# A change to a kernel

A Trainium2 kernel in Tile for eight cores. Each change is traced through the code before it is run; then its result is given, and at the end why.

## The inputs

From the reference program:

~~~python
kernel_name = 'mk_macaron_d1_jaxref_r4_fb561a'
~~~

The reference program's inputs, by name, type and shape, before any split over the cores:

~~~text
L0_attn_x: bfloat16 [8, 1024, 256]
L0_attn_w_qkv: bfloat16 [768, 256]
L0_attn_w_proj: bfloat16 [256, 256]
L0_attn_b_proj: bfloat16 [256]
L0_ffn_gate_w: bfloat16 [16, 256]
L0_ffn_gate_b: bfloat16 [16]
L0_ffn_We1: bfloat16 [16, 256, 128]
L0_ffn_be1: bfloat16 [16, 128]
L0_ffn_We2: bfloat16 [16, 128, 256]
L0_ffn_be2: bfloat16 [16, 256]
L0_ffn_We3: bfloat16 [16, 256, 128]
L0_ffn_be3: bfloat16 [16, 128]
L0_ffn_ws1: bfloat16 [256, 256]
L0_ffn_bs1: bfloat16 [256]
L0_ffn_ws2: bfloat16 [256, 256]
L0_ffn_bs2: bfloat16 [256]
L0_ffn_ws3: bfloat16 [256, 256]
L0_ffn_bs3: bfloat16 [256]
~~~

## The kernel

This version passes the check below.

~~~python
import concourse.bass as bass
import concourse.tile as tile
from concourse import mybir
from concourse.masks import make_identity
from concourse.kernels.custom_comms.mesh import tile_mesh_allgather_device
F32 = mybir.dt.float32
BF = mybir.dt.bfloat16
U32 = mybir.dt.uint32
ALU = mybir.AluOpType
ACTF = mybir.ActivationFunctionType
AX = mybir.AxisListType
P = 128
NT = 4
E = 16
C = 256
HT = NT * P
GROUPS = [list(range(8))]
def input_shard_spec():
    return {"L0_attn_x": (("core_a", "core_b"), "hbm", None)}
def flat(ap):
    return ap.rearrange("p a d -> p (a d)")
def kernel(tc, ins, outs):
    nc = tc.nc
    out = outs[0]
    x_in = ins["L0_attn_x"]
    from contextlib import ExitStack
    SYNC = mybir.DependencyInfo(mybir.DependencyClass.Sync, mybir.DependencyReason.DATA)
    ORDER = mybir.DependencyInfo(mybir.DependencyClass.NoSync, mybir.DependencyReason.DATA)
    with ExitStack() as ctx:
        cst = ctx.enter_context(tc.tile_pool(name="cst", bufs=1))
        wk = ctx.enter_context(tc.tile_pool(name="wk", bufs=2))
        sm = ctx.enter_context(tc.tile_pool(name="sm", bufs=2))
        hp = ctx.enter_context(tc.tile_pool(name="hp", bufs=4))
        up = ctx.enter_context(tc.tile_pool(name="up", bufs=22))
        ps_h = ctx.enter_context(tc.tile_pool(name="ps_h", bufs=3, space=bass.MemoryType.PSUM))
        ps_g = ctx.enter_context(tc.tile_pool(name="ps_g", bufs=1, space=bass.MemoryType.PSUM))
        ps_y = ctx.enter_context(tc.tile_pool(name="ps_y", bufs=2, space=bass.MemoryType.PSUM))
        ps_m = ctx.enter_context(tc.tile_pool(name="ps_m", bufs=2, space=bass.MemoryType.PSUM))
        dr = ctx.enter_context(tc.tile_pool(name="dr", bufs=2, space=bass.MemoryType.DRAM))
        xv = x_in.rearrange("b (p j) d -> p b (j d)", j=NT)
        xb = cst.tile([P, 2, NT, C], BF, name="xb")
        nc.sync.dma_start(out=flat(xb[:, 0, :, :]), in_=xv[:, 0, :])
        act0 = cst.tile([P, 1], F32, name="act0")
        nc.vector.memset(act0[:], 0.0)
        nc.scalar.activation(act0[:], act0[:], ACTF.Silu)
        gw_r = cst.tile([E, C], BF, name="gw_r")
        nc.scalar.dma_start(out=gw_r[:], in_=ins["L0_ffn_gate_w"][:, :])
        b_r = cst.tile([36, P], BF, name="b_r")
        nc.scalar.dma_start(out=b_r[0:16, :], in_=ins["L0_ffn_be1"][:, :])
        nc.scalar.dma_start(out=b_r[16:32, :], in_=ins["L0_ffn_be3"][:, :])
        nc.scalar.dma_start(out=b_r[32:34, :], in_=ins["L0_ffn_bs1"][:].rearrange("(m p) -> m p", m=2))
        nc.scalar.dma_start(out=b_r[34:36, :], in_=ins["L0_ffn_bs3"][:].rearrange("(m p) -> m p", m=2))
        bs2r = cst.tile([1, 2, C], BF, name="bs2r")
        nc.scalar.dma_start(out=bs2r[:], in_=ins["L0_ffn_bs2"][:].rearrange("(a o d) -> a o d", a=1, o=1).to_broadcast([1, 2, C]))
        gb = cst.tile([P, E], BF, name="gb")
        nc.scalar.dma_start(out=gb[:], in_=ins["L0_ffn_gate_b"][:].rearrange("(o e) -> o e", o=1).to_broadcast([P, E]))
        ws1 = cst.tile([P, 2, 256], BF, name="ws1")
        ws3 = cst.tile([P, 2, 256], BF, name="ws3")
        ws2 = cst.tile([P, 2, 256], BF, name="ws2")
        nc.sync.dma_start(out=ws1[:], in_=ins["L0_ffn_ws1"][:, :].rearrange("(p c) i -> p c i", c=2))
        nc.sync.dma_start(out=ws3[:], in_=ins["L0_ffn_ws3"][:, :].rearrange("(p c) i -> p c i", c=2))
        we1 = cst.tile([P, E, 2, P], BF, name="we1")
        we3 = cst.tile([P, E, 2, P], BF, name="we3")
        we2 = cst.tile([P, E, C], BF, name="we2")
        G = 4
        def load_h(g):
            sl = slice(g * G, (g + 1) * G)
            nc.sync.dma_start(
                out=we1[:, sl].rearrange("p e c i -> p e (c i)"),
                in_=ins["L0_ffn_We1"][sl].rearrange("e (p c) i -> p e (c i)", c=2),
            )
            nc.sync.dma_start(
                out=we3[:, sl].rearrange("p e c i -> p e (c i)"),
                in_=ins["L0_ffn_We3"][sl].rearrange("e (p c) i -> p e (c i)", c=2),
            )
        def load_y(g):
            sl = slice(g * G, (g + 1) * G)
            nc.sync.dma_start(out=we2[:, sl, :], in_=ins["L0_ffn_We2"][sl].rearrange("e p d -> p e d"))
        load_h(0)
        nc.sync.dma_start(out=flat(xb[:, 1, :, :]), in_=xv[:, 1, :])
        load_h(1)
        nc.sync.dma_start(out=ws2[:], in_=ins["L0_ffn_ws2"][:, :].rearrange("(m p) d -> p m d", m=2))
        load_y(0)
        load_h(2)
        load_y(1)
        load_h(3)
        load_y(2)
        load_y(3)
        be2r = cst.tile([64, C], BF, name="be2r")
        nc.scalar.dma_start(
            out=be2r[:],
            in_=ins["L0_ffn_be2"][:, :].rearrange("e (o d) -> e o d", o=1).to_broadcast([E, 4, C]),
        )
        bpr = cst.tile([1, 2, C], BF, name="bpr")
        nc.scalar.dma_start(out=bpr[:], in_=ins["L0_attn_b_proj"][:].rearrange("(a o d) -> a o d", a=1, o=1).to_broadcast([1, 2, C]))
        wq_r = cst.tile([P, 6, C], BF, name="wq_r")
        nc.sync.dma_start(out=wq_r[:], in_=ins["L0_attn_w_qkv"][:, :].rearrange("(o p) c -> p o c", p=P))
        wp_r = cst.tile([P, 2, C], BF, name="wp_r")
        nc.sync.dma_start(out=wp_r[:], in_=ins["L0_attn_w_proj"][:, :].rearrange("(o p) c -> p o c", p=P))
        eps_t = cst.tile([P, 2], F32, name="eps_t")
        nc.gpsimd.memset(eps_t[:], 1e-5)
        mhalf = cst.tile([P, 2], F32, name="mhalf")
        nc.gpsimd.memset(mhalf[:], -0.5)
        ident = cst.tile([P, P], BF, name="ident")
        make_identity(nc, ident[:])
        iota16 = cst.tile([P, E], F32, name="iota16")
        nc.gpsimd.iota(iota16[:], pattern=[[1, E]], base=0, channel_multiplier=0, allow_small_or_imprecise_dtypes=True)
        ones = cst.tile([1, P], BF, name="ones")
        nc.gpsimd.memset(ones[:], 1.0)
        vv = cst.tile([P, 2, NT, 2, 129], BF, name="vv")
        nc.gpsimd.memset(vv[:, :, :, :, 128:129].rearrange("p h j c o -> p (h j c) o"), 1.0)
        ltm = cst.tile([P, 4, 4], F32, name="ltm")
        nc.gpsimd.memset(ltm[:], 0.0)
        for g in range(1, 4):
            nc.gpsimd.memset(ltm[:, g, 0:g], 1e-30)
        warm = cst.tile([P, HT], BF, name="warm")
        nc.vector.memset(warm[:], 0.0)
        wps = ps_h.tile([P, HT], F32, tag="h", name="wps")
        for _ in range(10):
            nc.tensor.matmul(wps[:], lhsT=warm[:, 0:P], rhs=warm[:], start=True, stop=True)
        gwT = cst.tile([P, 2, E], BF, name="gwT")
        bT = cst.tile([P, 36], F32, name="bT")
        def small_weights():
            pt = ps_m.tile([P, 4, P], BF, tag="m", name="pt")
            for c in range(2):
                nc.tensor.transpose(pt[:, 0, c * E : (c + 1) * E], gw_r[:, c::2], ident[0:E, 0:E])
            nc.tensor.transpose(pt[:, 1, 0:36], b_r[:], ident[0:36, 0:36])
            nc.vector.tensor_copy(gwT[:], pt[:, 0, 0 : 2 * E].rearrange("p (c e) -> p c e", c=2))
            nc.vector.tensor_copy(bT[:], pt[:, 1, 0:36])
        be2m = cst.tile([64, 4, C], BF, name="be2m")
        bm = cst.tile([P, 8, 16], F32, name="bm")
        def late_constants():
            mask4 = cst.tile([64, 4], F32, name="mask4")
            nc.vector.tensor_reduce(
                mask4[:], ident[0:64, 0:64].rearrange("p (e j) -> p j e", j=4), axis=AX.X, op=ALU.add
            )
            for j in range(NT):
                nc.vector.tensor_scalar(be2m[:, j, :], be2r[:], mask4[:, j : j + 1], None, op0=ALU.mult)
            nc.vector.tensor_reduce(
                bm[:, :, 0:1], ident[:].rearrange("p (h e) -> p h e", e=16), axis=AX.X, op=ALU.add
            )
            nc.vector.tensor_copy(bm[:, :, 1:16], bm[:, :, 0:1].to_broadcast([P, 8, 15]))
        wqT = cst.tile([P, 2, 768], BF, name="wqT")
        wpT = cst.tile([P, 2, C], BF, name="wpT")
        def attn_weights():
            for c in range(2):
                for half in range(2):
                    pw = ps_m.tile([P, 4, P], BF, tag="m", name="pw")
                    for k in range(3):
                        nc.tensor.transpose(pw[:, k, :], wq_r[:, 3 * half + k, c::2], ident[:])
                    nc.scalar.copy(wqT[:, c, half * 384 : (half + 1) * 384], pw[:, 0:3, :].rearrange("p a b -> p (a b)"))
                pw = ps_m.tile([P, 4, P], BF, tag="m", name="pw")
                for k in range(2):
                    nc.tensor.transpose(pw[:, k, :], wp_r[:, k, c * P : (c + 1) * P], ident[:])
                nc.scalar.copy(wpT[:, c, :], pw[:, 0:2, :].rearrange("p a b -> p (a b)"))
        def layernorm(src):
            tT = wk.tile([P, 2, HT], BF, tag="hT", name="hT", bufs=4)
            for b in range(2):
                st = sm.tile([P, 2, 6], F32, tag="st", name="st", bufs=4)
                mv = sm.tile([P, 2, 2], F32, tag="mv", name="mv", bufs=4)
                ve = sm.tile([P, 2], F32, tag="ve", name="ve", bufs=4)
                rs = sm.tile([P, 2], F32, tag="rs", name="rs", bufs=4)
                hi = wk.tile([P, 2, C], BF, tag="hi", name="hi", bufs=4)
                for i in range(2):
                    nc.vector.bn_stats(st[:, i, :], src[:, 2 * b + i, :])
                    nc.vector.bn_aggr(mv[:, i, :], st[:, i, :])
                nc.gpsimd.tensor_tensor(ve[:], mv[:, :, 1], eps_t[:], op=ALU.add)
                nc.gpsimd.tensor_tensor(rs[:], ve[:], mhalf[:], op=ALU.pow)
                for i in range(2):
                    nc.vector.tensor_scalar(
                        hi[:, i, :], src[:, 2 * b + i, :], mv[:, i, 0:1], rs[:, i : i + 1], op0=ALU.subtract, op1=ALU.mult
                    )
                pp = ps_m.tile([P, 2, 2, P], BF, tag="m", name="pp")
                for i in range(2):
                    for c in range(2):
                        nc.tensor.transpose(pp[:, c, i, :], hi[:, i, c::2], ident[:])
                dst = tT[:, :, 2 * b * P : (2 * b + 2) * P]
                src_ps = pp[:].rearrange("p c i t -> p c (i t)")
                if b == 0:
                    nc.scalar.copy(dst, src_ps)
                else:
                    last = nc.vector.tensor_copy(dst, src_ps)
            return tT, last
        sh = [P, NT, E]
        def T(shape, name, dt=F32):
            return sm.tile(shape, dt, tag=name, name=name)
        def gate(hT):
            pg = ps_g.tile([P, NT, E], F32, tag="g", name="pg")
            for j in range(NT):
                for c in range(2):
                    nc.tensor.matmul(
                        pg[:, j, :], lhsT=hT[:, c, j * P : (j + 1) * P], rhs=gwT[:, c, :], start=(c == 0), stop=(c == 1)
                    )
            mx = T([P, NT, 1], "mx")
            nc.vector.tensor_reduce(mx[:], pg[:], axis=AX.X, op=ALU.max)
            lg = T(sh, "lg")
            nc.vector.tensor_tensor(lg[:], pg[:], mx[:].to_broadcast(sh), op=ALU.subtract)
            ex = T(sh, "ex")
            th = T(sh, "th")
            nc.scalar.activation(th[:], lg[:], ACTF.Tanh, scale=0.5)
            rd = T(sh, "rd")
            nc.vector.tensor_scalar(rd[:], th[:], -1.0, 1.0, op0=ALU.mult, op1=ALU.add)
            nc.vector.reciprocal(rd[:], rd[:])
            nc.vector.scalar_tensor_tensor(ex[:], th[:], 1.0, rd[:], op0=ALU.add, op1=ALU.mult)
            su = T([P, NT, 1], "su")
            nc.vector.tensor_reduce(su[:], ex[:], axis=AX.X, op=ALU.add)
            nc.vector.reciprocal(su[:], su[:])
            pr = T(sh, "pr")
            nc.vector.tensor_tensor(pr[:], ex[:], su[:].to_broadcast(sh), op=ALU.mult)
            sc = T(sh, "sc")
            nc.vector.tensor_tensor(
                sc[:], pr[:], gb[:].rearrange("p (o e) -> p o e", o=1).to_broadcast(sh), op=ALU.add
            )
            v = sc[:].rearrange("p j (q two) -> p (j q) two", two=2)
            m = T([P, NT * 4, 2], "m2")
            s = T([P, NT * 4, 2], "s2")
            nc.vector.tensor_tensor(flat(m[:]), v[:, :, 0], v[:, :, 1], op=ALU.max)
            nc.vector.tensor_tensor(flat(s[:]), v[:, :, 0], v[:, :, 1], op=ALU.add)
            gs = T([P, NT, 4], "gs")
            g2 = T([P, NT * 4], "g2")
            nc.vector.tensor_tensor(flat(gs[:]), m[:, :, 0], m[:, :, 1], op=ALU.add)
            nc.vector.tensor_tensor(g2[:], s[:, :, 0], s[:, :, 1], op=ALU.max)
            nc.vector.tensor_tensor(flat(gs[:]), flat(gs[:]), g2[:], op=ALU.max)
            sh4 = [P, NT, 4, 4]
            other = gs[:].rearrange("p j (o g) -> p j o g", o=1).to_broadcast(sh4)
            mine = gs[:].rearrange("p j (g o) -> p j g o", o=1).to_broadcast(sh4)
            gt = T(sh4, "gt")
            nc.vector.tensor_tensor(gt[:], mine, other, op=ALU.subtract)
            nc.vector.tensor_tensor(
                gt[:], gt[:], ltm[:].rearrange("p (o a) b -> p o a b", o=1).to_broadcast(sh4), op=ALU.is_lt
            )
            rk = T([P, NT, 4, 1], "rk")
            nc.vector.tensor_reduce(rk[:], gt[:], axis=AX.X, op=ALU.add)
            nc.vector.tensor_scalar(rk[:], rk[:], 1.5, -1e30, op0=ALU.is_gt, op1=ALU.mult)
            nc.vector.tensor_tensor(
                sc[:].rearrange("p j (g e) -> p j g e", g=4),
                sc[:].rearrange("p j (g e) -> p j g e", g=4),
                rk[:].to_broadcast(sh4),
                op=ALU.add,
            )
            v8 = T([P, NT, 8], "v8")
            i8 = T([P, NT, 8], "i8", U32)
            for j in range(NT):
                nc.vector.max_with_indices(v8[:, j, :], i8[:, j, :], sc[:, j, :])
            oh = T([P, 2, NT, E], "oh")
            nc.vector.tensor_tensor(
                oh[:],
                iota16[:].rearrange("p (a o e) -> p a o e", a=1, o=1).to_broadcast([P, 2, NT, E]),
                i8[:, :, 0:2].rearrange("p j (k o) -> p k j o", o=1).to_broadcast([P, 2, NT, E]),
                op=ALU.is_equal,
            )
            nc.vector.tensor_tensor(oh[:, 0, :, :], oh[:, 0, :, :], oh[:, 1, :, :], op=ALU.add)
            cm = T([P, E, NT], "cm", BF)
            nc.vector.tensor_tensor(cm[:].rearrange("p e j -> p j e"), oh[:, 0, :, :], pr[:], op=ALU.mult)
            pc = ps_g.tile([64, P], BF, tag="g", name="pc")
            nc.tensor.transpose(pc[:], flat(cm[:]), ident[:])
            cT = sm.tile([64, P], BF, tag="cT", name="cT", bufs=4)
            nc.vector.tensor_copy(cT[:], pc[:])
            cd = dr.tile([64, P], BF, tag="cd", name="cd")
            nc.sync.dma_start(out=cd[:], in_=cT[:])
            cb = wk.tile([P, E, HT], BF, tag="cb", name="cb")
            cdf = cd[:].rearrange("a b -> (a b)").rearrange("(o f) -> o f", o=1)
            cbs = []
            for g in range(4):
                i = nc.sync.dma_start(
                    out=flat(cb[:, 4 * g : 4 * g + 4, :]),
                    in_=cdf[:, g * 4 * HT : (g + 1) * 4 * HT].to_broadcast([P, 4 * HT]),
                )
                cbs.append(i)
            return cT, cb, cbs
        EXCH = 7
        UNITS = [("s", 0), ("s", 1)] + [("e", e) for e in range(E)]
        def unit_u(n, hT, after=None):
            kind, e = UNITS[n]
            p1 = ps_h.tile([P, HT], F32, tag="h", name="p1")
            p3 = ps_h.tile([P, HT], F32, tag="h", name="p3")
            for c in range(2):
                w = we1[:, e, c, :] if kind == "e" else ws1[:, c, e * P : (e + 1) * P]
                nc.tensor.matmul(p1[:], lhsT=w, rhs=hT[:, c, :], start=(c == 0), stop=(c == 1))
            for c in range(2):
                w = we3[:, e, c, :] if kind == "e" else ws3[:, c, e * P : (e + 1) * P]
                nc.tensor.matmul(p3[:], lhsT=w, rhs=hT[:, c, :], start=(c == 0), stop=(c == 1))
            col = e if kind == "e" else 32 + e
            col3 = 16 + e if kind == "e" else 34 + e
            s = hp.tile([P, HT], BF, tag="s", name="s")
            nc.scalar.activation(s[:], p1[:], ACTF.Silu, bias=bT[:, col : col + 1])
            u = up.tile([P, HT], BF, tag="u", name="u")
            if n % 2 == 1:
                t3 = hp.tile([P, HT], BF, tag="t3", name="t3")
                nc.scalar.activation(t3[:], p3[:], ACTF.Identity, bias=bT[:, col3 : col3 + 1])
                i = nc.vector.tensor_tensor(u[:], t3[:], s[:], op=ALU.mult)
            else:
                i = nc.vector.scalar_tensor_tensor(u[:], p3[:], bT[:, col3 : col3 + 1], s[:], op0=ALU.add, op1=ALU.mult)
            if after is not None:
                tc.add_manual_dep(i.ins, after.ins.name, ORDER, reason="the exchanged sums come first")
            return u
        def unit_c(n, u, cb):
            kind, e = UNITS[n]
            if kind == "e":
                nc.vector.tensor_tensor(u[:], u[:], cb[:, e, :], op=ALU.mult)
        def w2(n):
            kind, e = UNITS[n]
            return we2[:, e, :] if kind == "e" else ws2[:, e, :]
        def experts(hT, cT, cb, after=None):
            py = []
            for b in range(2):
                t = ps_y.tile([P, 2, C], F32, tag="y", name="py")
                nc.tensor.matmul(
                    flat(t[:]), lhsT=ones[:], rhs=flat(bs2r[:]), start=True, stop=False, skip_group_check=True
                )
                py.append(t)
            for n in range(len(UNITS)):
                u = unit_u(n, hT, after if n >= EXCH else None)
                unit_c(n, u, cb)
                for j in range(NT):
                    nc.tensor.matmul(
                        py[j // 2][:, j % 2, :], lhsT=u[:, j * P : (j + 1) * P], rhs=w2(n), start=False, stop=False, skip_group_check=True
                    )
            for j in range(NT):
                nc.tensor.matmul(
                    py[j // 2][:, j % 2, :], lhsT=cT[:], rhs=be2m[:, j, :], start=False, stop=True, skip_group_check=True
                )
            return py
        def residual(dst, py, src, b):
            nc.vector.scalar_tensor_tensor(
                flat(dst[:, 2 * b : 2 * b + 2, :]), flat(py[:]), 0.5, flat(src[:, 2 * b : 2 * b + 2, :]), op0=ALU.mult, op1=ALU.add
            )
        pid = nc.vector.partition_id()
        pair = pid // 2
        eps = 1.1920928955078125e-07
        bmf = flat(bm[:])
        def attention(h, x2, x3):
            nT, _ = layernorm(x2)
            for j in range(NT):
                pk = ps_m.tile([P, 512], F32, tag="m", name="pk")
                for k in range(2):
                    nc.tensor.matmul(pk[:], lhsT=nT[:, k, j * P : (j + 1) * P], rhs=wqT[:, k, 256:768], start=(k == 0), stop=(k == 1))
                kk = hp.tile([P, 256], BF, tag="kk", name="kk")
                nc.scalar.activation(kk[:], pk[:, 0:256], ACTF.Relu)
                nc.vector.tensor_copy(vv[:, h, j, :, 0:128], pk[:, 256:512].rearrange("p (c d) -> p c d", c=2))
                if j == 0:
                    kks = []
                kks.append(kk)
            cs = sm.tile([P, 2, 17], F32, tag="cs", name="cs")
            for c in range(2):
                pcx = ps_m.tile([P, 129], F32, tag="m", name="pcx")
                for j in range(NT):
                    nc.tensor.matmul(
                        pcx[:], lhsT=kks[j][:, c * P : (c + 1) * P], rhs=vv[:, h, j, c, :], start=(j == 0), stop=(j == NT - 1)
                    )
                pm = sm.tile([P, 8, 16], F32, tag="pm", name="pm")
                nc.vector.tensor_tensor(flat(pm[:]), pcx[:, 0:128], bmf, op=ALU.mult)
                nc.vector.tensor_reduce(cs[:, c, 0:16], pm[:].rearrange("p h d -> p d h"), axis=AX.X, op=ALU.add)
                cs_ins = nc.vector.tensor_copy(cs[:, c, 16:17], pcx[:, 128:129])
            allc = cst.tile([P, 4, 68], F32, name=f"allc{h}")
            tile_mesh_allgather_device(tc, allc[:].rearrange("p q (r f) -> p (q r) f", r=2), flat(cs[:]), "R p f -> S p R f", replica_groups=GROUPS)
            qT = wk.tile([P, 2, HT], BF, tag="qT", name="qT")
            for c in range(2):
                pq = ps_m.tile([P, HT], F32, tag="m", name="pq")
                for k in range(2):
                    nc.tensor.matmul(pq[:], lhsT=wqT[:, k, c * P : (c + 1) * P], rhs=nT[:, k, :], start=(k == 0), stop=(k == 1))
                nc.scalar.activation(qT[:, c, :], pq[:], ACTF.Relu)
            ct = sm.tile([P, 2, 17], F32, tag="ct", name="ct")
            ct_ins = nc.vector.tensor_tensor(
                flat(ct[:]),
                allc[:, bass.ds(pair, 1), 0:34].rearrange("p o f -> p (o f)"),
                allc[:, bass.ds(pair, 1), 34:68].rearrange("p o f -> p (o f)"),
                op=ALU.add,
            )
            cx = wk.tile([P, 2, P], BF, tag="cx", name="cx")
            kx = wk.tile([P, 2, 8], BF, tag="kx", name="kx")
            for c in range(2):
                nc.vector.tensor_scalar(kx[:, c, :], bm[:, :, 0], ct[:, c, 16:17], None, op0=ALU.mult)
                nc.vector.tensor_tensor(
                    cx[:, c, :].rearrange("p (h d) -> p h d", d=16),
                    bm[:],
                    ct[:, c : c + 1, 0:16].to_broadcast([P, 8, 16]),
                    op=ALU.mult,
                )
            for b in range(2):
                pz = ps_m.tile([P, 2, 16], F32, tag="m", name="pz")
                po = ps_m.tile([P, 2, C], F32, tag="m", name="po")
                for i in range(2):
                    j = 2 * b + i
                    for c in range(2):
                        nc.tensor.matmul(
                            pz[:, i, c * 8 : c * 8 + 8], lhsT=qT[:, c, j * P : (j + 1) * P], rhs=kx[:, c, :], start=True, stop=True
                        )
                for i in range(2):
                    j = 2 * b + i
                    for c in range(2):
                        o_ins = nc.tensor.matmul(
                            po[:, i, c * P : (c + 1) * P], lhsT=qT[:, c, j * P : (j + 1) * P], rhs=cx[:, c, :], start=True, stop=True
                        )
                z = sm.tile([P, 32, 1], F32, tag="z", name="z")
                zf = flat(z[:])
                nc.vector.tensor_scalar(zf, flat(pz[:]), eps, None, op0=ALU.add)
                nc.vector.reciprocal(zf, zf)
                at = wk.tile([P, 2, C], BF, tag="at", name="at")
                nc.vector.tensor_tensor(
                    at[:].rearrange("p a (g d) -> p (a g) d", d=16),
                    po[:].rearrange("p a (g d) -> p (a g) d", d=16),
                    z[:].to_broadcast([P, 32, 16]),
                    op=ALU.mult,
                )
                pa = ps_m.tile([P, 2, 2, P], BF, tag="m", name="pa")
                for i in range(2):
                    for c in range(2):
                        nc.tensor.transpose(pa[:, c, i, :], at[:, i, c * P : (c + 1) * P], ident[:])
                aT = wk.tile([P, 2, 2, P], BF, tag="aT", name="aT")
                nc.scalar.copy(aT[:].rearrange("p c i t -> p (c i t)"), pa[:].rearrange("p c i t -> p (c i t)"))
                pp = ps_m.tile([P, 2, C], F32, tag="m", name="pp")
                nc.tensor.matmul(
                    flat(pp[:]), lhsT=ones[:], rhs=flat(bpr[:]), start=True, stop=False, skip_group_check=True
                )
                for i in range(2):
                    for c in range(2):
                        nc.tensor.matmul(
                            pp[:, i, :], lhsT=aT[:, c, i, :], rhs=wpT[:, c, :], start=False, stop=(c == 1), skip_group_check=True
                        )
                nc.vector.tensor_tensor(
                    flat(x3[:, 2 * b : 2 * b + 2, :]), flat(x2[:, 2 * b : 2 * b + 2, :]), flat(pp[:]), op=ALU.add
                )
            return ct_ins, cs_ins
        ov = out.rearrange("(q b) (h p j) d -> b h p q j d", b=2, h=2, j=NT)
        def send(b, j0, j1, xo, after=()):
            n = (j1 - j0) * C
            every = cst.tile([P, 4, 2, n], BF, name=f"every{b}{j0}")
            tile_mesh_allgather_device(
                tc, every[:].rearrange("p q h f -> p (q h) f"), xo, "R p f -> S p R f", replica_groups=GROUPS, stream=f"o{b}{j0}"
            )
            for h, eng in ((0, nc.sync), (1, nc.sync if after else nc.scalar)):
                if j1 - j0 == NT:
                    dst = ov[b, h].rearrange("p q j d -> p q (j d)")
                    src = every[:, :, h, :]
                else:
                    for j in range(j0, j1):
                        eng.dma_start(out=ov[b, h, :, :, j, :], in_=every[:, :, h, (j - j0) * C : (j - j0 + 1) * C])
                    continue
                i = eng.dma_start(out=dst, in_=src)
                for a in after:
                    tc.add_manual_dep(i.ins, a.ins.name, ORDER, reason="the gate weights go first")
        small_weights()
        hT0, last = layernorm(xb[:, 0])
        cT0, cb0, _ = gate(hT0)
        with tc.issue_after(last.ins):
            late_constants()
            hT1, _ = layernorm(xb[:, 1])
            cT1, cb1, _ = gate(hT1)
            attn_weights()
        x2 = [cst.tile([P, NT, C], F32, name=f"x2_{h}") for h in range(2)]
        x3 = [cst.tile([P, NT, C], F32, name=f"x3_{h}") for h in range(2)]
        st1 = [(hT0, cT0, cb0), (hT1, cT1, cb1)]
        st2 = []
        ct_ins = None
        for h in range(2):
            py = experts(*st1[h], after=ct_ins)
            for b in range(2):
                residual(x2[h], py[b], xb[:, h], b)
            ct_ins, cs_ins = attention(h, x2[h], x3[h])
            if h == 1:
                for i in cbs[2:]:
                    tc.add_manual_dep(i.ins, cs_ins.ins.name, SYNC, reason="exchange first")
            hT, _ = layernorm(x3[h])
            cT, cb, cbs = gate(hT)
            st2.append((hT, cT, cb))
        py = experts(*st2[0], after=ct_ins)
        xo = wk.tile([P, NT, C], BF, tag="xo", name="xo0")
        for b in range(2):
            residual(xo, py[b], x3[0], b)
        send(0, 0, NT, flat(xo[:]), after=cbs)
        hT, cT, cb = st2[1]
        us = []
        for n in range(len(UNITS)):
            u = unit_u(n, hT)
            unit_c(n, u, cb)
            us.append(u)
        xo = wk.tile([P, NT, C], BF, tag="xo", name="xo1")
        for j in range(NT):
            t = ps_y.tile([P, C], F32, tag="y", name="pyl")
            nc.tensor.matmul(t[:], lhsT=ones[:], rhs=bs2r[:, 0, :], start=True, stop=False)
            for n in range(len(UNITS)):
                nc.tensor.matmul(t[:], lhsT=us[n][:, j * P : (j + 1) * P], rhs=w2(n), start=False, stop=False)
            nc.tensor.matmul(t[:], lhsT=cT[:], rhs=be2m[:, j, :], start=False, stop=True)
            nc.vector.scalar_tensor_tensor(xo[:, j, :], t[:], 0.5, x3[1][:, j, :], op0=ALU.mult, op1=ALU.add)
            send(1, j, j + 1, xo[:, j, :])
~~~

## The check

Each version is built for the chip and then run in the instruction-level simulator with its race detector on. The run must end, and the outputs must be finite and agree with the reference within bounds. A version can fail by a data race, a semaphore race, a deadlock, NaN or inf, wrong values, a read of memory that it has not written, or a refusal by the build. The simulator fills memory that was never written with NaN and refuses most reads of bytes that still belong to an earlier tile. Tile gives a tile its slot at its first write; tiles of one tag take their slots in the order in which the code first writes them, while other ready work may be reordered; a deadlock over slots is found when the kernel is built. The race detector takes semaphore waits and drains, with what follows from them, as order. Queue order serves between TensorE's matmuls and transposes, except in the row-tile case below; on another engine it does not order a compute instruction's write after an earlier compute instruction's read, whatever the distance. It also counts as data races, when nothing orders them, two engines on one PSUM bank and 32-partition quadrant, reads included; two matmuls from different row tiles of one tiling mode into one bank and quadrant; and two Pool instructions in which different Q7 cores both read or both write the same 16 partitions, the cores being counted from each operand's start partition. A wait on an engine's compute instruction covers its earlier compute instructions. Most reads of SBUF or PSUM bytes last written under another tensor's name are refused, padding included.

## Change 1, to the kernel above

~~~diff
--- before.py
+++ after.py
@@ -3,6 +3,8 @@
 from concourse import mybir
 from concourse.masks import make_identity
 from concourse.kernels.custom_comms.mesh import tile_mesh_allgather_device
+from concourse.libnrt import PhysicalAddress
+from concourse.replica_groups import get_dma_mask_from_physical, logical_to_physical_core_id
 F32 = mybir.dt.float32
 BF = mybir.dt.bfloat16
 U32 = mybir.dt.uint32
@@ -426,9 +428,24 @@
         def send(b, j0, j1, xo, after=()):
             n = (j1 - j0) * C
             every = cst.tile([P, 4, 2, n], BF, name=f"every{b}{j0}")
-            tile_mesh_allgather_device(
-                tc, every[:].rearrange("p q h f -> p (q h) f"), xo, "R p f -> S p R f", replica_groups=GROUPS, stream=f"o{b}{j0}"
-            )
+            with tc.collective(replica_groups=GROUPS, shared_outs=[every[:]], sems=1, stream=f"o{b}{j0}") as cc:
+                (recv,) = cc.sems
+                for arm in tc.SwitchCoreId([mybir.EngineType.Pool], n=128):
+                    rank = arm.logical % 8
+                    first = arm.logical - rank
+                    dst = logical_to_physical_core_id(first)
+                    pa = PhysicalAddress.from_phys(dst)
+                    masks = [get_dma_mask_from_physical(logical_to_physical_core_id(first + r), dst) for r in range(8)]
+                    cc.remote_dma(
+                        every[:, rank // 2, rank % 2, :],
+                        xo,
+                        remote_sem=recv,
+                        pid=pa.pnc,
+                        routing_id=pa.rid,
+                        dma_engine_mask=masks[rank],
+                    )
+                    if rank == 0:
+                        cc.wait_inc(recv, sum(m.bit_count() for m in masks), acquire=[every[:]])
             for h, eng in ((0, nc.sync), (1, nc.sync if after else nc.scalar)):
                 if j1 - j0 == NT:
                     dst = ov[b, h].rearrange("p q j d -> p q (j d)")
~~~

### Trace

1. Hunk by hunk.
 - Hunk 1 imports `PhysicalAddress`, `get_dma_mask_from_physical` and `logical_to_physical_core_id`. It touches no memory.
 - Hunk 2 replaces the library all-gather inside `send` with a hand-built collective. It touches the tile `every{b}{j0}` (bf16, `[128, 4, 2, n]`), the source `xo`, one semaphore `recv` per call, and the Pool queue through `SwitchCoreId([Pool], n=128)`. Streams `o{b}{j0}` keep their names. The output DMAs after it are unchanged. No PSUM bank or pool tag changes.

2. How many calls, and of what size? `send(0, 0, NT, ...)` has n = 4·256 = 1024, so `every00` is 128 × 8 × 1024 bf16, 16 KiB per partition. The last loop calls `send(1, j, j + 1, xo[:, j, :])` for j = 0..3, with n = 256 and 4 KiB each. These tiles existed before the change under the same names and sizes, so SBUF space does not grow.

3. Do shapes agree? `every[:, rank // 2, rank % 2, :]` is `[128, n]`. In the first call `flat(xo[:])` is `[128, 1024]`; in the later ones `xo[:, j, :]` is `[128, 256]`. Both sides are bf16, so the DMA casts nothing. Partitions come from dim 0, and every later dim steps along the row. The shape question closes on these slices.

4. Is the slot index the one the output expects? The old form flattened q and h to R = 2q + h. The new form uses q = rank // 2 and h = rank % 2. Rank 0 lands at (0, 0), rank 3 at (1, 1), rank 7 at (3, 1). The output reads `every[:, :, h, :]` against `ov[b, h]`, whose q axis has 4 entries. The placement is the same, so whatever arrives is in the correct slot.

5. Where does each arm send? With logical ids 0..7, `rank = arm.logical % 8` gives 0..7 and `first = arm.logical - rank` gives 0 each time.
 - Arm 0: dst = physical(0), writes `every[:, 0, 0, :]` on core 0.
 - Arm 3: dst = physical(0), writes `every[:, 1, 1, :]` on core 0.
 - Arm 7: dst = physical(0), writes `every[:, 3, 1, :]` on core 0.
 The variable `dst` is computed from `first`, never from a loop over r. Each arm contains a single `cc.remote_dma`. The `for r in range(8)` list builds masks only; it issues nothing. So eight transfers in all, and every one ends on the first core of the group. This is a gather to one core, where the old spec `"R p f -> S p R f"` filled a copy on every S.

6. Is the count on `recv` right for core 0? `masks[r]` is the mask for source r to dst, and arm r passes `masks[rank]`. The wait is for the sum of the bit counts of all eight. If each engine in a mask posts one increment, the total equals the wait exactly. The Trainium skill's page on DMA: Bandwidth & Descriptors says each participating engine's last descriptor posts a strongly ordered increment after that engine's data, and that only the full count means all data landed. The wait asks for the full total, so no partial set of senders can meet it. Whether `remote_dma` pads to 16 lies in unseen code. One semaphore per call and one wait value leave no second increment group to confuse with it, as far as the printed lines show.

7. Could `xo` be overwritten while a remote DMA still reads it? Tag `xo` has bufs 2 in `wk`, and only `xo0` and `xo1` are made. Each takes its own slot. Within `xo1` the j slices are disjoint: j = 0 covers columns 0..255 and j = 3 covers 768..1023. Nothing writes a slice after it is sent, so the source side closes.

8. Is core 0's read of `every` ordered? `cc.wait_inc(recv, ..., acquire=[every[:]])` runs in arm 0 and acquires the whole tile; the output DMAs come after it as readers of a tile listed in `shared_outs`. On core 0 the data has landed before the copies out.

9. What happens on cores 1..7? The guard is `if rank == 0:`, so they have no wait. The output code following the switch has no guard by core:
 `for h, eng in ((0, nc.sync), ...)` then `i = eng.dma_start(out=dst, in_=src)` with `src = every[:, :, h, :]`, and for single j `eng.dma_start(out=ov[b, h, :, :, j, :], in_=every[:, :, h, ...])`.
 Core 5 therefore copies its own `every00` to its own `out`. Who wrote the bytes of `every00` on core 5? By step 5 its own DMA went to core 0, as did all others. No memset touches `every`. Its `cst` slot (bufs=1, unique name) is never shared with another tag, so no earlier tile's data is there either; the bytes are simply never written.

10. Could an earlier local write or a shared output close this? Even core 5's own block `every[:, 2, 1, :]` is not written locally. `outs[0]` is a plain output of shape (8, 1024, 256), and each core runs the same copies over all of it: `ov` spans q = 0..3, b, h and j. Nothing shown says that `out` is checked on core 0 alone; `input_shard_spec` speaks only of an input. If the check looked only at core 0's copy, step 8 would make it right; the printed lines do not settle that.

11. How would it show? Never-written memory holds NaN. These DMAs copy bf16 bytes and compute nothing, so seven cores carry NaN from `every` into all of their `out`. The bytes belong to no earlier tile, so the refusal over stale data does not apply. The same event may be reported as a read of memory never written, which is the near rival.

12. Remaining places. Five collectives replace five, each with one semaphore, so the semaphores of a core are not pressed. The Pool queue gains the switch arms, whose neighbours are DMA issues rather than compute sharing partitions. No crossbar transpose runs in this kernel, so the skill's hang warning about transposes beside remote writes has no second party here. Waits exist only on core 0, and its eight senders all issue, so no cycle appears.

13. Weighing: index placement, wait total and source lifetime hold for core 0. The fault certain on every schedule is that cores 1..7 copy unwritten `every` into their outputs. Forecast: NaN in the outputs of the cores other than rank 0, with an unwritten-read report as second choice, and a pass only if core 0's output alone counts.

Verdict before the run: it produces NaN or inf (chance of passing: 30 in 100).

### Result

The version read memory that it had not written, or went out of bounds.

~~~text
concourse.bass_interp.WorkerFailure: Worker process crashed during simulation: 2 (exit code 1), 3 (exit code 1), 4 (exit code 1), 5 (exit code 1), 6 (exit code 1), 7 (exit code 1), 8 (exit code 1)
Worker 2 raised RuntimeError: Attempt to read data for sbuf tensor every00_1906 (id: 359) accessed memory that's uninitialized
(The other workers' errors are in this exception's `raised`, and on stderr.)
~~~

## Trying a fix

Step 9 found this fault: tensor every00_1906 is the `every00` of `send(0, 0, NT, ...)`, read unwritten in worker 2. Workers 2 to 8 are likely cores 1 to 7. Each arm must send to all eight cores, and every core must announce its own count.

~~~diff
--- before.py
+++ after.py
@@ -434,17 +434,17 @@
                     rank = arm.logical % 8
                     first = arm.logical - rank
-                    dst = logical_to_physical_core_id(first)
-                    pa = PhysicalAddress.from_phys(dst)
-                    masks = [get_dma_mask_from_physical(logical_to_physical_core_id(first + r), dst) for r in range(8)]
-                    cc.remote_dma(
-                        every[:, rank // 2, rank % 2, :],
-                        xo,
-                        remote_sem=recv,
-                        pid=pa.pnc,
-                        routing_id=pa.rid,
-                        dma_engine_mask=masks[rank],
-                    )
-                    if rank == 0:
-                        cc.wait_inc(recv, sum(m.bit_count() for m in masks), acquire=[every[:]])
+                    phys = [logical_to_physical_core_id(first + r) for r in range(8)]
+                    for dst in phys:
+                        pa = PhysicalAddress.from_phys(dst)
+                        cc.remote_dma(
+                            every[:, rank // 2, rank % 2, :],
+                            xo,
+                            remote_sem=recv,
+                            pid=pa.pnc,
+                            routing_id=pa.rid,
+                            dma_engine_mask=get_dma_mask_from_physical(phys[rank], dst),
+                        )
+                    masks = [get_dma_mask_from_physical(src, phys[rank]) for src in phys]
+                    cc.wait_inc(recv, sum(m.bit_count() for m in masks), acquire=[every[:]])
             for h, eng in ((0, nc.sync), (1, nc.sync if after else nc.scalar)):
                 if j1 - j0 == NT:
~~~

Eight senders now fill all eight blocks of `every` on each core, in all five calls, and each core's output copies wait for the sum of the masks directed at it. The risks are a receive total that differs between cores, a mask whose bit count is not the increment, and eight sends per arm on the Pool queue. The count formula is the one already used for core 0, so a pass is likely. Chance of passing: 77 in 100.

The patched version passed the check.

The run confirms that eight sends per arm fill `every` in all five calls and that each core's announced sum of mask bits is reached; it was not run on a chip. The patch cures the fault and gives up the gather to one core, while keeping the hand-built collective. "Each arm must send to all eight cores" is too strong: what is needed is that each core which runs the copies has all of its `every` written; guarding the copies by core was not tried.

## Why change 1 failed

The deciding rule, that an output DMA may not read SBUF memory that was never written, comes from the message and the check; the missing writer on seven cores comes from the code. The old all-gather, `"R p f -> S p R f"`, protected the same unguarded copies by filling every core's tile.

On a chip, which has no such refusal in the printed rules, those cores would likely copy leftover bytes into their outputs (not run), while core 0 still receives its eight blocks.

The trace in hindsight. The cause was right: steps 5 and 9 decided it. The reported form was the trace's second choice.

Step 11 is false in "seven cores carry NaN from `every` into all of their `out`": the read itself is refused first, and step 13 repeats it as "NaN in the outputs". For the same reason step 10's "step 8 would make it right" and step 13's pass "only if core 0's output alone counts" are false: the refusal comes whichever outputs are compared.

Step 9's "they have no wait" and step 12's "Waits exist only on core 0" are false: a reader after the join waits for the largest count over the arms, which the join pads up on the others. That count brings them no data. Step 8's `cc.wait_inc` "runs in arm 0" is false: it only declares the count.

Which outputs are compared stays open, since the patched version fills every core. Step 6's doubt about padding to 16 did not bite: the patched version uses the same sum of bit counts and passes.

To carry over. When an all-gather is replaced by sends to one core, check that every core which still runs the unguarded reads of the landing tile has a writer for all of it.
